# A change to a kernel

A Trainium2 kernel in raw Bass. Each change is traced through the code before it is run; then its result is given, and at the end why.

## The inputs

From the reference program:

~~~python
kernel_name = 'mk_gnn_ffn_d1_gnn_r64_161b16'
~~~

The reference program's inputs, by name, type and shape:

~~~text
x: float32 [10000, 512]
src: int32 [2500]
dst: int32 [2500]
L0_gnn_Wq: float32 [512, 512]
L0_gnn_Wk: float32 [512, 512]
L0_gnn_Wv: float32 [512, 512]
L0_gnn_Wo: float32 [512, 512]
L0_gnn_ln1_g: float32 [512]
L0_gnn_ln1_b: float32 [512]
L0_gnn_ln2_g: float32 [512]
L0_gnn_ln2_b: float32 [512]
L0_gnn_W1: float32 [512, 32]
L0_gnn_b1: float32 [32]
L0_gnn_W2: float32 [32, 512]
L0_gnn_b2: float32 [512]
L0_ffn_w_up: float32 [32, 512]
L0_ffn_w_down: float32 [512, 32]
~~~

## The kernel

This version passes the check below. Parts that the changes do not touch are left out, as marked.

~~~python
import concourse.bass as bass
from concourse import mybir
from contextlib import ExitStack
def gnn_ffn_kernel(nc, x, src, dst, Wq, Wk, Wv, Wo, ln1_g, ln1_b, ln2_g, ln2_b, W1, b1, W2, b2, w_up, w_down, out):
    F32, F32R, BF16, I32 = mybir.dt.float32, mybir.dt.float32r, mybir.dt.bfloat16, mybir.dt.int32
    ALU, ACT, AX = mybir.AluOpType, mybir.ActivationFunctionType, mybir.AxisListType
    P = 128
    N, D = x.shape
    E = src.shape[0]
    H, FF = 8, W1.shape[1]
    KC = D // P
    ROWS = 2 * P
    NODE_UNITS = -(-N // ROWS)
    LAST_BASE = N - ROWS
    EDGE_UNITS = -(-E // ROWS)
    ETILES = 2 * EDGE_UNITS
    EPAD = EDGE_UNITS * ROWS
    UNITS = NODE_UNITS + EDGE_UNITS
    EPS = 1e-5
    MAGIC = 1.5 * 2.0 ** 23
    NEG = -3.0e38
    SKIP = 1 << 20
    MSTEP0 = 4
    MLEN = 3
    M_ITERS = EDGE_UNITS
    NSTEP0 = MSTEP0 + MLEN * (M_ITERS + 1)
    SET_G = 11
    LO = 32
    HP = LO + H
    F_ITERS = (EDGE_UNITS - 2) // 2
# ... lines 31 to 33 left out
    sb = lambda shape, dt=F32: es.enter_context(nc.sbuf_tensor(f"sb{next(serial)}", shape, dt))
    ps = lambda: es.enter_context(nc.psum_tensor(f"bank{next(serial)}", [P, 512], F32))
    sem = lambda name: es.enter_context(nc.semaphore(name))
    two = lambda shape, dt=F32: [sb(shape, dt), sb(shape, dt)]
    with es:
# ... lines 39 to 41 left out
        w1_sb, w1g, wd_raw = sb([P, KC, FF]), sb([P, KC, 3, FF]), sb([P, KC, FF])
        g1_bc, g2_bc, bln2_bc = sb([P, D]), sb([P, D]), sb([P, D])
        g1_col, bln1_col, b1_col, c1_col = sb([P, KC]), sb([P, KC]), sb([3 * FF, 1]), sb([3 * FF, 1])
        w2e = sb([3 * FF + 2, D], F32R)
# ... lines 46 to 52 left out
        headsel, headexp = sb([P, KC, HP]), sb([HP, KC, P], F32R)
        xin, xb, x1, res = (two([P, 2, D]) for _ in range(4))
        xn, xg1, s, sg, um, qm = (sb([P, 2, D]) for _ in range(6))
        junk = sb([P, 4, D], BF16)
        w2f, wu_raw, wu_t, w2lo = qm[0:3 * FF + 1, 0, :], qm[0:FF, 1, :], sg[0:FF, 0, :], sg[:, 1, :]
        brow = um[3 * FF:3 * FF + 1, 0, :]
        hexp = [x1[j][0:HP, 0, :].rearrange("h (k c) -> h k c", k=KC) for j in range(2)]
        xT, xqT = sb([P, KC, ROWS]), sb([P, KC, ROWS], BF16)
        hTe = two([3 * FF + 2, ROWS], F32R)
        hfull = sb([2 * FF, ROWS])
        q2, q2T = sb([P, 2, FF], BF16), sb([2 * FF, P], BF16)
        st, mv, tR, R, Rm = two([P, 2, 6]), two([P, 2, 2]), sb([P, 2]), two([P, 2]), two([P, 2])
        mvn = sb([P, 2])
        ssum, mneg, ss2, t2, r2 = two([P, 2]), two([P, 2]), two([P, 2]), sb([P, 2]), two([P, 2])
        xsum, m3neg, ss3, t3, r3 = two([P, 2]), two([P, 2]), two([P, 2]), sb([P, 2]), two([P, 2])
        am, amr, ainv, K, rs1 = sb([P, 2]), sb([P, 2]), sb([P, 2]), two([P, 2]), two([P, 2])
        h1, h2, h3 = (sb([P, 2, FF]) for _ in range(3))
        hmx, hmc, hinv, rs2 = sb([P, 2]), sb([P, 2]), sb([P, 2]), two([P, 2])
        eg = sb([P, 4, D])
        est, emv, etr, er, erm = sb([P, 4, 6]), sb([P, 4, 2]), sb([P, 4]), sb([P, 4]), sb([P, 4])
        emn = sb([P, 4])
        fr = sb([P, ETILES])
        hT = sb([P, 2, KC, ROWS])
        kq, prod, vS, wv = two([P, 2, ROWS]), sb([P, KC, ROWS]), sb([P, KC, ROWS]), two([P, ROWS])
        aT = sb([P, KC, EPAD + 1])
        dstrow_i = aT[0:HP, 0, :].bitcast(I32)
        mx, zz, dd, wc, rz = (sb([HP, ROWS + 1]), sb([HP, ROWS + 1]), sb([HP, 2, ROWS]), sb([HP, 2, ROWS]),
                              sb([HP, ROWS]))
        abf = dd
        ab = sb([HP, 2, ROWS], F32R)
        xg = [eg[:, 0:2, :], eg[:, 2:4, :]]
        y = hT[:, 0].rearrange("p k r -> p (k r)").rearrange("p (j d) -> p j d", j=2)
        aC = [hT[:, 1], wq_sb[:, :, 0:ROWS]]
        res_e = [t[:].rearrange("p k r -> p (k r)").rearrange("p (j d) -> p j d", j=2) for t in (prod, vS)]
        eidx, gidx, sidx = sb([P, 4], I32), two([P, 2], I32), two([P, 2], I32)
        TP, FB, SMQ, SMZ, EB = [ps(), ps()], [ps(), ps()], ps(), ps(), [ps(), ps()]
        wo_in, w_in, l_in, qkv_in, blo_in, set_v, set_g, set_pe, set_a = (sem(n) for n in ("wo_in", "w_in", "l_in", "qkv_in", "blo_in", "set_v", "set_g", "set_pe", "set_a"))
        xload = [sem("xload0"), sem("xload1")]
        odone = [sem("odone0"), sem("odone1")]
        sdone = [sem("sdone0"), sem("sdone1")]
        A_bn, A_mv, R_t, R_s = sem("A_bn"), sem("A_mv"), sem("R_t"), sem("R_s")
        xn_s, xg1_s, xb_s, hlo_s, lists_s = (sem(n) for n in ("xn_s", "xg1_s", "xb_s", "hlo_s", "lists_s"))
        xt_pe, xT_s, z_s, hT_s, f_s = (sem(n) for n in ("xt_pe", "xT_s", "z_s", "hT_s", "f_s"))
        s_s, mneg_s, sq2_s, t2_s, r2_s, sg_s = (sem(n) for n in (
            "s_s", "mneg_s", "sq2_s", "t2_s", "r2_s", "sg_s"))
        x1_s, m3neg_s, um_s, sq3_s, t3_s, r3_s = (sem(n) for n in (
            "x1_s", "m3neg_s", "um_s", "sq3_s", "t3_s", "r3_s"))
        F_c, K_s = sem("F_c"), sem("K_s")
        qm_s, xq_pe, xqT_s, up_s = sem("qm_s"), sem("xq_pe"), sem("xqT_s"), sem("up_s")
        G_c, G_d, q2_s, q2_pe, q2T_s, dn_s, res_s = (sem(n) for n in (
            "G_c", "G_d", "q2_s", "q2_pe", "q2T_s", "dn_s", "res_s"))
        egl, eb_s, emv_s, etr_s, er_s, eh_s = (sem(n) for n in ("egl", "eb_s", "emv_s", "etr_s", "er_s", "eh_s"))
        et_pe, hTe_s, qk_pe, kq_s, prod_s, e_pe = (sem(n) for n in ("et_pe", "eT_s", "qk_pe", "kq_s", "prod_s", "e_pe"))
        sm_c, dd_s, wc_s, abh_s, ab_s, v_pe, vS_s, bc_pe, wv_s, sc_s = (sem(n) for n in (
            "sm_c", "dd_s", "wc_s", "abh_s", "ab_s", "v_pe", "vS_s", "bc_pe", "wv_s", "sc_s"))
        xgl = [sem("xgl0"), sem("xgl1")]
        y_s, aC_s, o_pe = sem("y_s"), [sem("aC0_s"), sem("aC1_s")], sem("o_pe")
        eidx_s, gidx_s, sidx_s = sem("eidx_s"), sem("gidx_s"), sem("sidx_s")
        block = es.enter_context(nc.Block())
        def bc_rows(t, n):
            return t[:].unsqueeze(1).broadcast_to([P, n, D])
        def bc_last(t, n):
            return t[:].unsqueeze(2).broadcast_to([P, 2, n])
        def back(q, par, k):
            n = par - k
            return q + n // 2, n % 2
        def num(q, par):
            return 2 * q + par
        def at_least(eng, sm, value):
            if not (isinstance(value, int) and value <= 0):
                eng.wait_ge(sm, value)
        def m_step(h, r, t):
            c = MLEN * r + t
            return MSTEP0 // 2 + MLEN * h + c // 2, c % 2
        def live_at(step):
            return lambda k: 0 <= step - k < UNITS
        always = lambda k: True
        nothing = lambda: None
        @block.sync
        def _(sp):
# ... lines 133 to 135 left out
            def load(q, par, base):
                u = num(q, par)
                at_least(sp, xn_s, 2 * (u - 1))
                at_least(sp, xb_s, u - 1)
                sp.dma_start(xin[par][:], x[base, :].rearrange("(j p) d -> p j d", p=P)).then_inc(xload[par], 16)
            def store(q, par, lo):
                sp.wait_ge(res_s, 2 * num(q, par) + 2)
                for j in range(2):
                    sp.dma_start(out[lo(j), :], res[par][:, j, :]).then_inc(odone[par], 16)
# ... lines 145 to 147 left out
            load(0, 1, rows(0, 1))
            for t, v in ((w1_sb, mat(W1)), (g1_bc, ln1_g.partition_broadcast(P)), (g2_bc, ln2_g.partition_broadcast(P)),
                         (bln2_bc, ln2_b.partition_broadcast(P)), (g1_col, col(ln1_g)), (bln1_col, col(ln1_b)),
                         (wd_raw, mat(w_down)), (wu_raw, w_up)):
# ... lines 152 to 173 left out
            for step in range(MSTEP0):
                q, par = divmod(step + 2, 2)
                load(q, par, rows(q, par))
                if step >= 3:
                    q, par = divmod(step - 3, 2)
                    store(q, par, orow(q, par))
            with sp.Fori(MSTEP0 // 2, NODE_UNITS // 2 - 2) as i:
# ... lines 181 to 189 left out
            def load_aT(k):
                if k > 1:
                    sp.wait_ge(o_pe, 2 * (k - 1))
                sp.dma_start(aC[k % 2], aT[:, :, k * ROWS + 1:(k + 1) * ROWS + 1]).then_inc(aC_s[k % 2], 16)
# ... lines 194 to 197 left out
            for u in range(NODE_UNITS - 6, NODE_UNITS):
                q, par = divmod(u, 2)
                if u > NODE_UNITS - 6:
                    load_aT(u - (NODE_UNITS - 7))
# ... lines 202 to 209 left out
        def _(dve):
            V = nc.vector
            def edge_lists():
                dve.wait_ge(l_in, 16 * 7)
                V.tensor_tensor(sbias[:], dstrow_i[:, 1:EPAD + 1], dstrow_i[:, 0:EPAD], ALU.not_equal)
                V.tensor_tensor(notlast[:], nxt_i[:], dst_i[:], ALU.is_equal)
                V.tensor_scalar(gdst_i[:], dst_i[:], 0, None, ALU.max).then_inc(lists_s, 1)
                dve.wait_ge(lists_s, 1)
                V.memset(sbias[:, 0:1], 1.0)
                V.memset(aT[:, :, 0:1], 0.0).then_inc(sc_s, 4)
                V.tensor_scalar(notlast[:], notlast[:], float(SKIP), None, ALU.mult).then_inc(lists_s, 1)
                dve.wait_ge(lists_s, 2)
                V.tensor_scalar(sbias[:], sbias[:], NEG, None, ALU.mult)
                V.tensor_tensor(sct_i[:], notlast[:], gdst_i[:], ALU.add).then_inc(lists_s, 1)
            def stage_A(q, par):
                dve.wait_ge(xload[par], 16 * q + 16)
                for j in range(2):
                    V.bn_stats(st[par][:, j, :], xin[par][:, j, :]).then_inc(A_bn, 1)
            def aggregate(q, par):
                u = num(q, par)
                for j in range(2):
                    dve.wait_ge(A_bn, 2 * u + 1 + j)
                    dve.nop(nofuse=True)
                    V.bn_aggr(mv[par][:, j, :], st[par][:, j, :]).then_inc(A_mv, 1)
            def stage_A_edge(q, par, k):
                u = num(q, par)
                dve.wait_ge(xgl[par], 32 * (q - NODE_UNITS // 2) + 32)
                if not isinstance(k, int) or k > 0:
                    dve.wait_ge(xn_s, 2 * u)
                for j in range(2):
                    dve.wait_ge(o_pe, 2 * k + 1 + j)
                    V.scalar_tensor_tensor(y[:, j, :], xg[par][:, j, :], fr[:, bass.ds(2 * k + j, 1)], EB[j][:],
                                           ALU.mult, ALU.add).then_inc(y_s, 1)
                for j in range(2):
                    dve.wait_ge(y_s, 2 * k + 1 + j)
                    V.bn_stats(st[par][:, j, :], y[:, j, :]).then_inc(A_bn, 1)
            def stage_C(q, par, j):
                u = num(q, par)
                if j == 0:
                    dve.wait_ge(xg1_s, u + 1)
                    at_least(dve, sq2_s, 2 * u)
                dve.wait_ge(f_s, 2 * u + 1 + j)
                V.scalar_tensor_tensor(s[:, j, :], FB[j][:], 1.0, xg1[:, j, :], ALU.mult, ALU.add,
                                       accum_out=ssum[par][:, j:j + 1]).then_inc(s_s, 1)
            def s_mean(q, par):
                u = num(q, par)
                dve.wait_ge(s_s, 2 * u + 2)
                V.tensor_scalar(mneg[par][:], ssum[par][:], -1.0 / D, None, ALU.mult).then_inc(mneg_s, 1)
            def stage_D(q, par, j):
                u = num(q, par)
                if j == 0:
                    dve.wait_ge(mneg_s, u + 1)
                    at_least(dve, x1_s, 2 * u)
                V.scalar_tensor_tensor(sg[:, j, :], s[:, j, :], mneg[par][:, j:j + 1], g2_bc[:], ALU.add,
                                       ALU.mult).then_inc(sg_s, 1)
            def stage_E(q, par):
                u = num(q, par)
                dve.wait_ge(sg_s, 2 * u + 2)
                dve.wait_ge(r2_s, u + 1)
                dve.wait_ge(xb_s, u + 1)
                at_least(dve, res_s, 2 * (u - 1))
                for j in range(2):
                    V.scalar_tensor_tensor(x1[par][:, j, :], sg[:, j, :], r2[par][:, j:j + 1], xb[par][:, j, :],
                                           ALU.mult, ALU.add, accum_out=xsum[par][:, j:j + 1]).then_inc(x1_s, 1)
            def x1_mean(q, par):
                u = num(q, par)
                dve.wait_ge(x1_s, 2 * u + 2)
                V.tensor_scalar(m3neg[par][:], xsum[par][:], -1.0 / D, None, ALU.mult).then_inc(m3neg_s, 1)
            def stage_F1(q, par):
                u = num(q, par)
                dve.wait_ge(um_s, 2 * u + 2)
                V.tensor_reduce(am[:], um[:], AX.X, ALU.max, apply_absolute_value=True).then_inc(F_c, 1)
            def stage_F2(q, par, n):
                u = num(q, par)
                dve.wait_ge(F_c, 4 * u + n)
                if n == 1:
                    dve.wait_ge(r3_s, u + 1)
                    V.tensor_tensor(amr[:], am[:], r3[par][:], ALU.mult).then_inc(F_c, 1)
                elif n == 2:
                    V.tensor_scalar(amr[:], amr[:], EPS, None, ALU.max).then_inc(F_c, 1)
# ... lines 290 to 292 left out
                else:
                    V.scalar_tensor_tensor(K[par][:], ainv[:], 127.0, r3[par][:], ALU.mult, ALU.mult).then_inc(K_s, 1)
            def stage_G(q, par, n):
                u = num(q, par)
# ... lines 297 to 316 left out
                else:
                    dve.wait_ge(G_d, u + 1)
                    at_least(dve, q2_pe, u)
                    V.tensor_scalar(q2[:], h1[:], MAGIC, MAGIC, ALU.add, ALU.subtract).then_inc(q2_s, 1)
            def stage_H(q, par, edge):
                u = num(q, par)
                if edge:
                    at_least(dve, sidx_s, u - NODE_UNITS)
                else:
                    at_least(dve, odone[par], 32 * q)
                dest = (res_e if edge else res)[par]
                for j in range(2):
                    dve.wait_ge(dn_s, 2 * u + 1 + j)
                    V.scalar_tensor_tensor(dest[:, j, :], FB[j][:], rs2[par][:, j:j + 1], x1[par][:, j, :],
                                           ALU.mult, ALU.add).then_inc(res_s, 1)
            def hidden_low(q, par):
                u = num(q, par)
                dve.wait_ge(hT_s, 2 * u + 2)
                V.tensor_tensor(hTe[par][FF:2 * FF, :], hfull[FF:, :], hTe[par][FF:2 * FF, :].bitcast(F32),
                                ALU.subtract).then_inc(hlo_s, 1)
            def step(q, par, live=always, k=None, edge_result=False, gaps={}):
                gap = lambda name: gaps.get(name, nothing)()
                unit = lambda n: back(q, par, n)
                run = lambda n, stage, *a: stage(*unit(n), *a) if live(n) else None
                if k is None:
                    run(0, stage_A)
                    gap("stats")
                    run(4, stage_H, edge_result)
                    run(0, aggregate)
                else:
                    run(0, stage_A_edge, k)
                    run(0, aggregate)
                    run(4, stage_H, edge_result)
                gap("A")
                run(2, stage_E)
                run(1, hidden_low)
                run(2, x1_mean)
                gap("E")
                for n in (1, 2, 3):
                    run(3, stage_G, n)
                run(1, stage_C, 0)
                run(3, stage_G, 4)
                run(1, stage_C, 1)
                run(3, stage_G, 5)
                run(1, s_mean)
                run(3, stage_G, 6)
                gap("G6")
                run(3, stage_G, 7)
                gap("G7")
                run(3, stage_G, 8)
                run(2, stage_F1)
                gap("F1")
                run(1, stage_D, 0)
                run(2, stage_F2, 1)
                run(1, stage_D, 1)
                for n in (2, 3, 4):
                    run(2, stage_F2, n)
            def edge_stats(i):
                dve.wait_ge(egl, 64 * i + 64)
                for j in range(4):
                    V.bn_stats(est[:, j, :], eg[:, j, :]).then_inc(eb_s, 1)
                for j in range(4):
                    dve.wait_ge(eb_s, 4 * i + 1 + j)
                    dve.nop(nofuse=True)
                    V.bn_aggr(emv[:, j, :], est[:, j, :]).then_inc(emv_s, 1)
            def edge_exponents(i):
                c = 5 * i
                sbw = sbias[:, bass.ds(i * ROWS, ROWS)]
                e = SMZ[0:HP, 0:ROWS]
                dve.wait_ge(e_pe, i + 1)
                at_least(dve, ab_s, i)
                V.tensor_tensor_scan(mx[:, 1:], sbw, e, mx[:, 0:1], ALU.add, ALU.max).then_inc(sm_c, 1)
                dve.wait_ge(sm_c, c + 1)
                V.tensor_tensor(dd[:, 0, :], e, mx[:, 1:], ALU.subtract).then_inc(dd_s, 1)
                V.tensor_tensor(dd[:, 1, :], mx[:, 0:ROWS], mx[:, 1:], ALU.subtract).then_inc(sm_c, 1)
                dve.wait_ge(sm_c, c + 2)
                V.tensor_tensor(dd[:, 1, :], dd[:, 1, :], sbw, ALU.min).then_inc(dd_s, 1)
                V.tensor_copy(mx[:, 0:1], mx[:, ROWS:ROWS + 1])
            def edge_weights(i):
                c = 5 * i
                dve.wait_ge(wc_s, i + 1)
                V.tensor_tensor_scan(zz[:, 1:], wc[:, 1, :], wc[:, 0, :], zz[:, 0:1], ALU.mult,
                                     ALU.add).then_inc(sm_c, 1)
                dve.wait_ge(sm_c, c + 3)
                V.reciprocal(rz[:], zz[:, 1:])
                V.tensor_tensor(wc[:, 1, :], wc[:, 1, :], zz[:, 0:ROWS], ALU.mult).then_inc(sm_c, 1)
                dve.wait_ge(sm_c, c + 4)
                V.tensor_copy(zz[:, 0:1], zz[:, ROWS:ROWS + 1])
                V.tensor_tensor(abf[:], wc[:], rz[:].unsqueeze(1).broadcast_to([HP, 2, ROWS]),
                                ALU.mult).then_inc(sm_c, 1)
            def edge_low(i):
                dve.wait_ge(abh_s, i + 1)
                V.tensor_tensor(ab[LO:, :, :], abf[LO:, :, :], ab[LO:, :, :].bitcast(F32),
                                ALU.subtract).then_inc(ab_s, 1)
            def edge_weigh(i, m):
                dve.wait_ge(vS_s, 2 * i + 1 + m // 2)
                dve.wait_ge(bc_pe, 4 * i + 1 + m)
                V.tensor_tensor(wv[m % 2][:], EB[m % 2][:, 0:ROWS], vS[:, m, :], ALU.mult).then_inc(wv_s, 1)
            def edge_scan(i, m):
                dve.wait_ge(wv_s, 4 * i + 1 + m)
                V.tensor_tensor_scan(aT[:, m, bass.ds(i * ROWS + 1, ROWS)], EB[m % 2][:, ROWS:2 * ROWS], wv[m % 2][:],
                                     aT[:, m, bass.ds(i * ROWS, 1)], ALU.mult, ALU.add).then_inc(sc_s, 1)
# ... lines 419 to 470 left out
            for t in range(1, MSTEP0):
                step(*divmod(t, 2), live_at(t), gaps={"A": edge_lists if t == 1 else nothing})
            def m_body(h, r, first=False, last=False):
                i = 2 * h + r
                now = lambda f, *a: nothing if last else lambda: f(i, *a)
                before = lambda f, *a: nothing if first else lambda: f(i - 1, *a)
                seq = lambda *fs: lambda: [f() for f in fs]
                step(*m_step(h, r, 0), gaps={"E": now(edge_stats), "F1": before(edge_exponents)})
                step(*m_step(h, r, 1), gaps={"E": before(edge_weights), "F1": before(edge_low)})
                step(*m_step(h, r, 2), gaps={"stats": before(edge_weigh, 0), "A": before(edge_scan, 0),
                                             "E": seq(before(edge_weigh, 1), before(edge_weigh, 2),
                                                      before(edge_scan, 1), before(edge_scan, 2)),
                                             "G6": before(edge_weigh, 3), "G7": before(edge_scan, 3)})
            m_body(0, 0, first=True)
            m_body(0, 1)
# ... lines 486 to 489 left out
            for t in range(NSTEP0, NODE_UNITS):
                step(*divmod(t, 2))
            for t in range(NODE_UNITS, NODE_UNITS + 4):
                step(*divmod(t, 2), k=t - NODE_UNITS)
            with dve.Fori(2, F_ITERS) as i:
                for par in range(2):
                    step(NODE_UNITS // 2 + i, par, k=2 * i + par, edge_result=True)
            for t in range(UNITS - 2, UNITS + 4):
                step(*divmod(t, 2), live_at(t), k=t - NODE_UNITS, edge_result=True)
        @block.scalar
        def _(act):
            A = nc.scalar
            def normalise(q, par, edge):
                u = num(q, par)
                act.wait_ge(R_s, u + 1)
                at_least(act, xg1_s, u)
                at_least(act, xt_pe, 2 * u)
                rows = y if edge else xin[par]
                for j in range(2):
                    A.activation(xn[:, j, :], rows[:, j, :], ACT.Identity, bias=Rm[par][:, j:j + 1],
                                 scale=R[par][:, j:j + 1]).then_inc(xn_s, 1)
            def quantise(q, par):
                u = num(q, par)
                act.wait_ge(K_s, u + 1)
                at_least(act, xq_pe, 2 * u)
                for j in range(2):
                    A.activation(qm[:, j, :], um[:, j, :], ACT.Identity, bias=posmagic[:],
                                 scale=K[par][:, j:j + 1]).then_inc(qm_s, 1)
            def evict_xqT(q, par):
                u = num(q, par)
                at_least(act, up_s, u)
                for b in range(2):
                    act.wait_ge(xq_pe, 2 * u + 1 + b)
                    A.activation(xqT[:, 2 * b:2 * b + 2, :].rearrange("p k r -> p (k r)"), TP[b][:], ACT.Identity,
                                 bias=negmagic[:]).then_inc(xqT_s, 1)
            def square_s(q, par):
                u = num(q, par)
                act.wait_ge(mneg_s, u + 1)
                for j in range(2):
                    A.activation(junk[:, j, :], s[:, j, :], ACT.Square, bias=mneg[par][:, j:j + 1],
                                 accum_out=ss2[par][:, j:j + 1]).then_inc(sq2_s, 1)
            def centre_x1(q, par):
                u = num(q, par)
                act.wait_ge(m3neg_s, u + 1)
                for j in range(2):
                    A.activation(um[:, j, :], x1[par][:, j, :], ACT.Identity,
                                 bias=m3neg[par][:, j:j + 1]).then_inc(um_s, 1)
            def square_x1(q, par):
                act.wait_ge(m3neg_s, num(q, par) + 1)
                for j in range(2):
                    A.activation(junk[:, 2 + j, :], x1[par][:, j, :], ACT.Square, bias=m3neg[par][:, j:j + 1],
                                 accum_out=ss3[par][:, j:j + 1]).then_inc(sq3_s, 1)
            def evict_xT(q, par):
                u = num(q, par)
                at_least(act, z_s, u)
                for b in range(2):
                    act.wait_ge(xt_pe, 2 * u + 1 + b)
                    A.activation(xT[:, 2 * b:2 * b + 2, :].rearrange("p k r -> p (k r)"), TP[b][:],
                                 ACT.Copy).then_inc(xT_s, 1)
            def evict_q2T(q, par):
                act.wait_ge(q2_pe, num(q, par) + 1)
                at_least(act, dn_s, 2 * num(q, par))
                A.activation(q2T[:], SMQ[0:2 * FF, 64:64 + P // 2].bitcast(BF16), ACT.Copy).then_inc(q2T_s, 1)
            def relu(q, par):
                u = num(q, par)
                act.wait_ge(z_s, u + 1)
                at_least(act, f_s, 2 * (u - 1))
                at_least(act, hlo_s, u)
                A.activation(hTe[par][0:3 * FF, :], SMZ[0:3 * FF, 0:ROWS], ACT.Relu, bias=c1_col[:]).then_inc(hT_s, 1)
                A.activation(hfull[FF:, :], SMZ[FF:2 * FF, 0:ROWS], ACT.Relu, bias=c1_col[FF:2 * FF]).then_inc(hT_s, 1)
            def step(q, par, live=always, edge=False, gaps={}):
                gap = lambda name: gaps.get(name, nothing)()
                run = lambda n, stage, *a: stage(*back(q, par, n), *a) if live(n) else None
                gap("start")
                run(1, relu)
                gap("relu")
                run(3, evict_xqT)
                run(0, normalise, edge)
                gap("xn")
                run(2, square_x1)
                gap("sq3")
                run(2, centre_x1)
                gap("um")
                run(0, evict_xT)
                gap("xT")
                run(3, evict_q2T)
                gap("q2T")
                run(1, square_s)
                gap("sq2")
                run(2, quantise)
                gap("qm")
            def edge_norm(i):
                act.wait_ge(er_s, i + 1)
                for j in range(4):
                    A.activation(eg[:, j, :], eg[:, j, :], ACT.Identity, bias=erm[:, j:j + 1],
                                 scale=er[:, j:j + 1]).then_inc(eh_s, 1)
            def edge_hT(i, r):
                act.wait_ge(et_pe, 4 * i + 1 + r)
                A.activation(hT[:, r // 2, 2 * (r % 2):2 * (r % 2) + 2, :].rearrange("p k r -> p (k r)"),
                             EB[r % 2][:], ACT.Copy).then_inc(hTe_s, 1)
            def edge_kq(i, m):
                act.wait_ge(qk_pe, 4 * i + 1 + m)
                at_least(act, prod_s, 4 * i - 1 + m)
                A.activation(kq[m % 2][:].rearrange("p s r -> p (s r)"), EB[m % 2][:], ACT.Copy).then_inc(kq_s, 1)
            def edge_v(i, r):
                act.wait_ge(v_pe, 2 * i + 1 + r)
                A.activation(vS[:, 2 * r:2 * r + 2, :].rearrange("p k r -> p (k r)"), EB[r][:],
                             ACT.Copy).then_inc(vS_s, 1)
            def edge_exp(i):
                act.wait_ge(dd_s, 2 * i + 2)
                A.activation(wc[:].rearrange("p s r -> p (s r)"), dd[:].rearrange("p s r -> p (s r)"), ACT.Exp,
                             scale=float(D // H) ** -0.5).then_inc(wc_s, 1)
            def edge_high(i):
                act.wait_ge(sm_c, 5 * i + 5)
                at_least(act, bc_pe, 4 * i)
                A.activation(ab[:].rearrange("p s r -> p (s r)"), abf[:].rearrange("p s r -> p (s r)"),
                             ACT.Copy).then_inc(abh_s, 1)
            def weights():
                act.wait_ge(set_pe, 2)
                A.activation(wupT[:].rearrange("p k f -> p (k f)"), TP[0][:, 0:KC * FF // 2].bitcast(BF16), ACT.Copy)
                A.activation(wdT[:], TP[1][0:2 * FF, 0:D // 2].bitcast(BF16), ACT.Copy).then_inc(set_a, 1)
            for t in range(MSTEP0):
                step(*divmod(t, 2), live_at(t), gaps={"xn": weights if t == 0 else nothing})
            def m_body(h, r, first=False, last=False):
                i = 2 * h + r
                now = lambda f, *a: nothing if last else lambda: f(i, *a)
                before = lambda f, *a: nothing if first else lambda: f(i - 1, *a)
                seq = lambda *fs: lambda: [f() for f in fs]
                step(*m_step(h, r, 0), gaps={"start": before(edge_kq, 3), "um": before(edge_v, 0), "xT": now(edge_norm),
                                             "sq2": before(edge_v, 1), "qm": before(edge_exp)})
                step(*m_step(h, r, 1), gaps={"relu": seq(now(edge_hT, 0), now(edge_hT, 1)),
                                             "xn": seq(now(edge_hT, 2), now(edge_hT, 3)), "sq3": before(edge_high),
                                             "q2T": now(edge_kq, 0), "qm": now(edge_kq, 1)})
                step(*m_step(h, r, 2), gaps={"xT": now(edge_kq, 2)})
            m_body(0, 0, first=True)
            m_body(0, 1)
            with act.Fori(1, M_ITERS // 2) as h:
                m_body(h, 0)
                m_body(h, 1)
            m_body(M_ITERS // 2, 0, last=True)
            for t in range(NSTEP0, NODE_UNITS):
                step(*divmod(t, 2))
            with act.Fori(NODE_UNITS // 2, UNITS // 2) as i:
                for par in range(2):
                    step(i, par, edge=True)
            for t in range(UNITS, UNITS + 3):
                step(*divmod(t, 2), live_at(t))
        @block.gpsimd
        def _(pool):
            G = nc.gpsimd
            G.memset(ident[:], 0.0)
            G.memset(headsel[:], 0.0)
            for t in hexp:
                G.memset(t, 1.0)
            G.memset(posmagic[:], MAGIC).then_inc(set_g, 1)
            done = iter(range(1, SET_G))
            def select(t, compare_op, fill, base, pattern, channel_multiplier):
                pool.wait_ge(set_g, next(done))
                G.affine_select(out=t, in_=t, compare_op=compare_op, fill=fill, base=base, pattern=pattern,
                                channel_multiplier=channel_multiplier).then_inc(set_g, 1)
            select(ident[:], ALU.not_equal, 1.0, 0, [[-1, P]], 1)
            half = P // 2
            for r in range(2):
                for c in (0, LO):
                    select(headsel[r * half:(r + 1) * half, :, c:c + H], ALU.not_equal, 1.0, -r, [[-2, KC], [1, H]], 0)
            for c, t in enumerate(hexp):
                select(t, ALU.is_ge, 0.0, half * c * LO, [[P, KC], [1, P]], -half)
                select(t, ALU.is_ge, 0.0, half - 1 - half * c * LO, [[-P, KC], [-1, P]], half)
            pool.wait_ge(set_g, next(done))
            G.tensor_copy(ident_bf[:], ident[:]).then_inc(set_g, 1)
            def rows_scale(q, par, node):
                u = num(q, par)
                pool.wait_ge(A_mv, 2 * u + 2)
                pool.nop(nofuse=True)
                if node:
                    G.tensor_scalar(tR[:], mv[par][:, :, 1], 1.0 + EPS, EPS * EPS, ALU.mult, ALU.add).then_inc(R_t, 1)
                else:
                    G.tensor_scalar(tR[:], mv[par][:, :, 1], 1.0, EPS, ALU.mult, ALU.add).then_inc(R_t, 1)
                G.tensor_scalar(mvn[:], mv[par][:, :, 0], -1.0, 0.0, ALU.mult, ALU.add)
                pool.wait_ge(R_t, 2 * u + 1)
                G.tensor_tensor(R[par][:], tR[:], neghalf[:, 0:2], ALU.pow).then_inc(R_t, 1)
                pool.wait_ge(R_t, 2 * u + 2)
                G.tensor_tensor(Rm[par][:], mvn[:], R[par][:], ALU.mult).then_inc(R_s, 1)
            def add_b(q, par, rows):
                u = num(q, par)
                at_least(pool, x1_s, 2 * (u - 1))
                G.tensor_tensor(xb[par][:], rows[par][:], bc_rows(bln2_bc, 2), ALU.add).then_inc(xb_s, 1)
            def s_scale(q, par):
                u = num(q, par)
                pool.wait_ge(sq2_s, 2 * u + 2)
                pool.nop(nofuse=True)
                G.tensor_scalar(t2[:], ss2[par][:], 1.0 / D, EPS, ALU.mult, ALU.add).then_inc(t2_s, 1)
                pool.wait_ge(t2_s, u + 1)
                G.tensor_tensor(r2[par][:], t2[:], neghalf[:, 0:2], ALU.pow).then_inc(r2_s, 1)
            def gain1(q, par):
                u = num(q, par)
                pool.wait_ge(xn_s, 2 * u + 2)
                at_least(pool, s_s, 2 * u)
                G.tensor_tensor(xg1[:], xn[:], bc_rows(g1_bc, 2), ALU.mult).then_inc(xg1_s, 1)
            def x1_scale(q, par):
                u = num(q, par)
                pool.wait_ge(sq3_s, 2 * u + 2)
                pool.nop(nofuse=True)
                G.tensor_scalar(t3[:], ss3[par][:], 1.0 / D, EPS, ALU.mult, ALU.add).then_inc(t3_s, 1)
                pool.wait_ge(t3_s, u + 1)
                G.tensor_tensor(r3[par][:], t3[:], neghalf[:, 0:2], ALU.pow).then_inc(r3_s, 1)
            def step(q, par, live=always, k=None, gaps={}):
                gap = lambda name: gaps.get(name, nothing)()
                run = lambda n, stage, *a: stage(*back(q, par, n), *a) if live(n) else None
                gap("start")
                run(1, gain1)
                run(2, s_scale)
                run(0, rows_scale, k is None)
                gap("R")
                run(1, add_b, xin if k is None or k == 0 else xg)
                gap("b")
                run(2, x1_scale)
                gap("r3")
            def gather_edges(i):
                at_least(pool, et_pe, 4 * i)
                G.tensor_copy(eidx[:, 0:2], src_i[:, bass.ds(2 * i, 2)])
                G.tensor_copy(eidx[:, 2:4], gdst_i[:, bass.ds(2 * i, 2)]).then_inc(eidx_s, 1)
                pool.wait_ge(eidx_s, i + 1)
                pool.nop(nofuse=True)
                for t in range(4):
                    G.indirect_dma_start(eg[:, t, :], None, x[:, :],
                                         bass.IndirectOffsetOnAxis(ap=eidx[:, t:t + 1], axis=0)).then_inc(egl, 16)
            def edge_scale(i):
                pool.wait_ge(emv_s, 4 * i + 4)
                pool.nop(nofuse=True)
                G.tensor_scalar(emn[:], emv[:, :, 0], -1.0, 0.0, ALU.mult, ALU.add)
                G.tensor_scalar(etr[:], emv[:, :, 1], 1.0, EPS, ALU.mult, ALU.add).then_inc(etr_s, 1)
                pool.wait_ge(etr_s, 2 * i + 1)
                G.tensor_tensor(er[:], etr[:], neghalf[:], ALU.pow).then_inc(etr_s, 1)
                pool.wait_ge(etr_s, 2 * i + 2)
                G.tensor_copy(fr[:, bass.ds(2 * i, 2)], er[:, 2:4])
                G.tensor_tensor(erm[:], emn[:], er[:], ALU.mult).then_inc(er_s, 1)
            def edge_prod(i, m):
                pool.wait_ge(kq_s, 4 * i + 1 + m)
                at_least(pool, e_pe, i)
                G.tensor_tensor(prod[:, m, :], kq[m % 2][:, 0, :], kq[m % 2][:, 1, :], ALU.mult).then_inc(prod_s, 1)
            def gather_dst(par, k):
                G.tensor_copy(gidx[par][:], gdst_i[:, bass.ds(2 * k, 2)]).then_inc(gidx_s, 1)
                pool.wait_ge(gidx_s, k + 1)
                pool.nop(nofuse=True)
                for j in range(2):
                    G.indirect_dma_start(xg[par][:, j, :], None, x[:, :],
                                         bass.IndirectOffsetOnAxis(ap=gidx[par][:, j:j + 1], axis=0)
                                         ).then_inc(xgl[par], 16)
            def scatter(h, par):
                k = 2 * h + par
                pool.wait_ge(res_s, 2 * (NODE_UNITS + k) + 2)
                at_least(pool, sdone[1 - par], 32 * (h + par))
                G.tensor_copy(sidx[par][:], sct_i[:, bass.ds(2 * k, 2)]).then_inc(sidx_s, 1)
                pool.wait_ge(sidx_s, k + 1)
                pool.nop(nofuse=True)
                for j in range(2):
                    G.indirect_dma_start(out[:, :], bass.IndirectOffsetOnAxis(ap=sidx[par][:, j:j + 1], axis=0),
                                         res_e[par][:, j, :], None, bounds_check=N - 1,
                                         oob_is_err=False).then_inc(sdone[par], 16)
            pool.wait_ge(set_v, 4)
            step(0, 0, live_at(0))
            pool.wait_ge(set_v, 16)
            for t in range(1, MSTEP0):
                step(*divmod(t, 2), live_at(t))
            pool.wait_ge(lists_s, 3)
            gather_edges(0)
            def m_body(h, r, first=False, last=False, more=True):
                i = 2 * h + r
                now = lambda f, *a: nothing if last else lambda: f(i, *a)
                before = lambda f, *a: nothing if first else lambda: f(i - 1, *a)
                seq = lambda *fs: lambda: [f() for f in fs]
                step(*m_step(h, r, 0), gaps={"R": before(edge_prod, 2), "b": before(edge_prod, 3)})
                step(*m_step(h, r, 1), gaps={"start": now(edge_scale), "r3": now(edge_prod, 0)})
                step(*m_step(h, r, 2), gaps={"r3": seq((lambda: gather_edges(i + 1)) if more else nothing,
                                                       now(edge_prod, 1))})
            m_body(0, 0, first=True)
            m_body(0, 1)
            with pool.Fori(1, M_ITERS // 2 - 1) as h:
                m_body(h, 0)
                m_body(h, 1)
            m_body(M_ITERS // 2 - 1, 0)
            m_body(M_ITERS // 2 - 1, 1, more=False)
            m_body(M_ITERS // 2, 0, last=True, more=False)
            pool.wait_ge(et_pe, 4 * M_ITERS)
            gather_dst(0, 0)
            gather_dst(1, 1)
            for t in range(NSTEP0, NODE_UNITS):
                step(*divmod(t, 2))
            NH = NODE_UNITS // 2
            for k in range(EDGE_UNITS + 4):
                h, par = divmod(k, 2)
                def write():
                    if k == 4:
                        pool.wait_ge(odone[0], 32 * (NODE_UNITS // 2))
                        pool.wait_ge(odone[1], 32 * (NODE_UNITS // 2))
                    if k >= 4:
                        scatter(h - 2, par)
                def gather():
                    if 1 <= k < EDGE_UNITS - 1:
                        pool.wait_ge(xb_s, NODE_UNITS + k)
                        gather_dst(1 - par, k + 1)
                step(NH + h, par, live_at(NODE_UNITS + k), k=k, gaps={"b": gather, "r3": write})
            for par in range(2):
                pool.wait_ge(sdone[par], 32 * (EDGE_UNITS // 2))
        @block.tensor
        def _(pe):
            T = nc.tensor
# ... lines 798 to 814 left out
            def transpose_rows(rows, count):
                for b in range(2):
                    yield b
                    for kk in range(2):
                        k = 2 * b + kk
                        for j in range(2):
                            last = T.transpose(TP[b][:, kk * ROWS + j * P:kk * ROWS + (j + 1) * P],
                                               rows[:, j, k * P:(k + 1) * P], ident[:])
                    last.then_inc(count, 1)
            def transpose_xq(q, par):
                u = num(q, par)
                pe.wait_ge(qm_s, 2 * u + 2)
                for b in transpose_rows(qm, xq_pe):
                    pe.wait_ge(xT_s, 2 * min_unit(u + 2) + 1 + b)
            def up(q, par):
                u = num(q, par)
                pe.wait_ge(xqT_s, 2 * u + 2)
                at_least(pe, q2T_s, u)
                for j in range(2):
                    for k in range(KC):
                        last = T.matmul(SMQ[:, j * FF:(j + 1) * FF], xqT[:, k, j * P:(j + 1) * P], wupT[:, k, :],
                                        start=(k == 0), stop=(k == KC - 1))
                last.then_inc(up_s, 1)
            def transpose_x(q, par, quant):
                u = num(q, par)
                pe.wait_ge(xn_s, 2 * u + 2)
                for b in transpose_rows(xn, xt_pe):
                    if quant:
                        pe.wait_ge(xqT_s, 2 * (u - 3) + 1 + b)
                    else:
                        at_least(pe, xT_s, 2 * (u - 1) + 1 + b)
            def transpose_q2(q, par):
                u = num(q, par)
                pe.wait_ge(q2_s, u + 1)
                pe.nop(nofuse=True)
                T.transpose(SMQ[0:2 * FF, 64:64 + P // 2].bitcast(BF16), q2[:].rearrange("p j f -> p (j f)"),
                            ident_bf[:]).then_inc(q2_pe, 1)
            def hidden(q, par, scores):
                u = num(q, par)
                pe.wait_ge(xT_s, 2 * u + 2)
                at_least(pe, hT_s, 2 * u)
                if scores is not None:
                    pe.wait_ge(sm_c, 5 * scores + 2)
                for k in range(KC):
                    last = T.matmul(SMZ[0:3 * FF, 0:ROWS], w1g[:, k, :, :].rearrange("p c f -> p (c f)"), xT[:, k, :],
                                    start=(k == 0), stop=(k == KC - 1))
                last.then_inc(z_s, 1)
            def down(q, par):
                u = num(q, par)
                pe.wait_ge(q2T_s, u + 1)
                pe.wait_ge(s_s, 2 * min_unit(u + 2) + 2)
                for j in range(2):
                    T.matmul(FB[j][:], q2T[j * FF:(j + 1) * FF, :], wdT[j * FF:(j + 1) * FF, :], start=True,
                             stop=True).then_inc(dn_s, 1)
            def ffn(q, par, after_down):
                u = num(q, par)
                pe.wait_ge(hlo_s, u + 1)
                for j in range(2):
                    if after_down:
                        pe.wait_ge(res_s, 2 * (u - 3) + 1 + j)
                    else:
                        at_least(pe, s_s, 2 * (u - 1) + 1 + j)
                    T.matmul(FB[j][:], hTe[par][:, j * P:(j + 1) * P], w2e[:], start=True, stop=True).then_inc(f_s, 1)
            def min_unit(u):
                return min(u, UNITS - 1) if isinstance(u, int) else u
            def step(q, par, live=always, scores=None, gaps={}):
                gap = lambda name: gaps.get(name, nothing)()
                run = lambda n, stage, *a: stage(*back(q, par, n), *a) if live(n) else None
                run(1, hidden, scores)
                gap("z")
                run(3, transpose_xq)
                gap("xqT")
                run(3, up)
                gap("up")
                run(1, ffn, live(4))
                gap("f")
                run(0, transpose_x, live(3))
                gap("xT")
                run(3, transpose_q2)
                gap("q2T")
                run(3, down)
                gap("down")
            def edge_transpose(i, r):
                side, b = divmod(r, 2)
                pe.wait_ge(eh_s, 4 * i + (2 if side == 0 else 4))
                if r < 2:
# ... lines 901 to 909 left out
            def edge_qk(i, m, first):
                if m == 0:
                    pe.wait_ge(hTe_s, 4 * i + 4)
                elif m >= 2 and first:
                    pe.wait_ge(kq_s, 4 * i - 1 + m)
                elif m >= 2:
                    pe.wait_ge(sc_s, 4 * i + 1 + m)
                for side, w in ((0, wk_sb), (1, wq_sb)):
                    for k in range(KC):
                        last = T.matmul(EB[m % 2][:, side * ROWS:(side + 1) * ROWS], w[:, k, m * P:(m + 1) * P],
                                        hT[:, side, k, :], start=(k == 0), stop=(k == KC - 1))
                last.then_inc(qk_pe, 1)
            def edge_scores(g, q, par):
                pe.wait_ge(prod_s, 4 * g + 4)
                pe.wait_ge(hT_s, 2 * num(q, par))
                for m in range(KC):
                    last = T.matmul(SMZ[0:HP, 0:ROWS], headsel[:, m, :], prod[:, m, :], start=(m == 0), stop=(m == KC - 1))
                last.then_inc(e_pe, 1)
            def edge_v(g, r):
                pe.wait_ge(kq_s, 4 * g + 3 + r)
                for mm in range(2):
                    m = 2 * r + mm
                    for k in range(KC):
                        last = T.matmul(EB[r][:, mm * ROWS:(mm + 1) * ROWS], wv_sb[:, k, m * P:(m + 1) * P],
                                        hT[:, 0, k, :], start=(k == 0), stop=(k == KC - 1))
                last.then_inc(v_pe, 1)
            def edge_broadcast(g, m, last):
                if m == 0:
                    pe.wait_ge(ab_s, g + 1)
                if m < 2 and last:
                    pe.wait_ge(vS_s, 2 * g + 1 + m)
                elif m < 2:
                    pe.wait_ge(kq_s, 4 * g + 5 + m)
                else:
                    pe.wait_ge(sc_s, 4 * g + 3 + m)
                T.matmul(EB[m % 2][:], headexp[:, m, :], ab[:].rearrange("h s r -> h (s r)"), start=True,
                         stop=True).then_inc(bc_pe, 1)
            def edge_output(h, par, j):
                k = num(h, par)
                if j == 0:
                    pe.wait_ge(aC_s[par], 16 * h + 16)
                at_least(pe, y_s, 2 * (k - 1) + 1 + j)
                for c in range(KC):
                    last = T.matmul(EB[j][:], aC[par][:, c, j * P:(j + 1) * P], wo_sb[:, c, :], start=(c == 0),
                                    stop=(c == KC - 1))
                last.then_inc(o_pe, 1)
            def output_gaps(h, par):
                return {"xqT": lambda: edge_output(h, par, 0), "xT": lambda: edge_output(h, par, 1)}
            for t in range(MSTEP0):
                step(*divmod(t, 2), live_at(t), gaps={"up": (lambda: pe.wait_ge(blo_in, 16)) if t == 1 else nothing})
            def m_body(h, r, first=False, last=False):
                i = 2 * h + r
                now = lambda f, *a: nothing if last else lambda: f(i, *a)
                before = lambda f, *a: nothing if first else lambda: f(i - 1, *a)
                seq = lambda *fs: lambda: [f() for f in fs]
                step(*m_step(h, r, 0), gaps={"xqT": before(edge_v, 0), "xT": before(edge_scores, *m_step(h, r, 0)),
                                             "q2T": before(edge_v, 1)})
                step(*m_step(h, r, 1), scores=None if first else i - 1, gaps={
                    "z": seq(now(edge_transpose, 0), now(edge_transpose, 1)),
                    "xqT": seq(now(edge_transpose, 2), now(edge_transpose, 3)),
                    "xT": now(edge_qk, 0, first), "q2T": now(edge_qk, 1, first),
                    "down": before(edge_broadcast, 0, last)})
                step(*m_step(h, r, 2), gaps={
                    "xqT": before(edge_broadcast, 1, last), "up": before(edge_broadcast, 2, last),
                    "f": before(edge_broadcast, 3, last), "xT": now(edge_qk, 2, first), "q2T": now(edge_qk, 3, first)})
            m_body(0, 0, first=True)
            m_body(0, 1)
# ... lines 977 to 980 left out
            for t in range(NSTEP0, NODE_UNITS - 1):
                step(*divmod(t, 2))
            NH = NODE_UNITS // 2
            step(NH - 1, 1, gaps=dict(output_gaps(0, 0), z=lambda: pe.wait_ge(wo_in, 16)))
            with pe.Fori(0, F_ITERS) as i:
                for par in range(2):
                    step(NH + i, par, gaps=output_gaps(i + par, 1 - par))
            step(NH + F_ITERS, 0, gaps=output_gaps(F_ITERS, 1))
            for t in range(UNITS - 1, UNITS + 3):
                step(*divmod(t, 2), live_at(t))
_INS = ['x', 'src', 'dst', 'L0_gnn_Wq', 'L0_gnn_Wk', 'L0_gnn_Wv', 'L0_gnn_Wo', 'L0_gnn_ln1_g', 'L0_gnn_ln1_b',
        'L0_gnn_ln2_g', 'L0_gnn_ln2_b', 'L0_gnn_W1', 'L0_gnn_b1', 'L0_gnn_W2', 'L0_gnn_b2', 'L0_ffn_w_up',
        'L0_ffn_w_down']
def kernel(**inputs):
# ... lines 995 to 1000 left out
    for name in _INS:
        a = _np.ascontiguousarray(inputs[name])
        arrays[f"in_{name}_dram"] = a
        args.append(nc.dram_tensor(f"in_{name}_dram", a.shape, _mybir.dt.from_np(a.dtype), kind="ExternalInput").ap())
    args.append(nc.dram_tensor("out_dram", inputs['x'].shape, _mybir.dt.from_np(_np.dtype('float32')),
# ... lines 1006 to 1010 left out
~~~

## The check

Each version is built for the chip and then run in the instruction-level simulator with its race detector on. The run must end, and the outputs must be finite and agree with the reference within bounds. A version can fail by a data race, a semaphore race, a deadlock, NaN or inf, wrong values, a read of memory that it has not written, or a refusal by the build. The simulator fills memory that was never written with NaN and refuses most reads of bytes that still belong to an earlier tile. The race detector takes semaphore waits and drains, with what follows from them, as order. Queue order serves between TensorE's matmuls and transposes, except in the row-tile case below; on another engine it does not order a compute instruction's write after an earlier compute instruction's read, whatever the distance. It also counts as data races, when nothing orders them, two engines on one PSUM bank and 32-partition quadrant, reads included; two matmuls from different row tiles of one tiling mode into one bank and quadrant; and two Pool instructions in which different Q7 cores both read or both write the same 16 partitions, the cores being counted from each operand's start partition. A wait on an engine's compute instruction covers its earlier compute instructions. Most reads of SBUF or PSUM bytes last written under another tensor's name are refused, padding included.

## Change 1, to the kernel above

~~~diff
--- before.py
+++ after.py
@@ -95,6 +95,7 @@
         xt_pe, xT_s, z_s, hT_s, f_s = (sem(n) for n in ("xt_pe", "xT_s", "z_s", "hT_s", "f_s"))
         s_s, mneg_s, sq2_s, t2_s, r2_s, sg_s = (sem(n) for n in (
             "s_s", "mneg_s", "sq2_s", "t2_s", "r2_s", "sg_s"))
+        sgc_s = sem("sgc_s")
         x1_s, m3neg_s, um_s, sq3_s, t3_s, r3_s = (sem(n) for n in (
             "x1_s", "m3neg_s", "um_s", "sq3_s", "t3_s", "r3_s"))
         F_c, K_s = sem("F_c"), sem("K_s")
@@ -248,6 +249,7 @@
                 if j == 0:
                     dve.wait_ge(xg1_s, u + 1)
                     at_least(dve, sq2_s, 2 * u)
+                    at_least(dve, sg_s, 2 * u)
                 dve.wait_ge(f_s, 2 * u + 1 + j)
                 V.scalar_tensor_tensor(s[:, j, :], FB[j][:], 1.0, xg1[:, j, :], ALU.mult, ALU.add,
                                        accum_out=ssum[par][:, j:j + 1]).then_inc(s_s, 1)
@@ -368,7 +370,8 @@
                 gap("F1")
                 run(1, stage_D, 0)
                 run(2, stage_F2, 1)
-                run(1, stage_D, 1)
+                if k is not None:
+                    run(1, stage_D, 1)
                 for n in (2, 3, 4):
                     run(2, stage_F2, n)
             def edge_stats(i):
@@ -534,6 +537,11 @@
                 for j in range(2):
                     A.activation(um[:, j, :], x1[par][:, j, :], ACT.Identity,
                                  bias=m3neg[par][:, j:j + 1]).then_inc(um_s, 1)
+            def centre_s(q, par):
+                u = num(q, par)
+                act.wait_ge(mneg_s, u + 1)
+                at_least(act, x1_s, 2 * u)
+                A.activation(sg[:, 1, :], s[:, 1, :], ACT.Identity, bias=mneg[par][:, 1:2]).then_inc(sgc_s, 1)
             def square_x1(q, par):
                 act.wait_ge(m3neg_s, num(q, par) + 1)
                 for j in range(2):
@@ -574,6 +582,8 @@
                 gap("xT")
                 run(3, evict_q2T)
                 gap("q2T")
+                if not edge:
+                    run(1, centre_s)
                 run(1, square_s)
                 gap("sq2")
                 run(2, quantise)
@@ -633,7 +643,7 @@
                 for par in range(2):
                     step(i, par, edge=True)
             for t in range(UNITS, UNITS + 3):
-                step(*divmod(t, 2), live_at(t))
+                step(*divmod(t, 2), live_at(t), edge=True)
         @block.gpsimd
         def _(pool):
             G = nc.gpsimd
@@ -686,6 +696,9 @@
                 pool.wait_ge(xn_s, 2 * u + 2)
                 at_least(pool, s_s, 2 * u)
                 G.tensor_tensor(xg1[:], xn[:], bc_rows(g1_bc, 2), ALU.mult).then_inc(xg1_s, 1)
+            def gain2(q, par):
+                pool.wait_ge(sgc_s, num(q, par) + 1)
+                G.tensor_tensor(sg[:, 1, :], sg[:, 1, :], g2_bc[:], ALU.mult).then_inc(sg_s, 1)
             def x1_scale(q, par):
                 u = num(q, par)
                 pool.wait_ge(sq3_s, 2 * u + 2)
@@ -696,7 +709,6 @@
             def step(q, par, live=always, k=None, gaps={}):
                 gap = lambda name: gaps.get(name, nothing)()
                 run = lambda n, stage, *a: stage(*back(q, par, n), *a) if live(n) else None
-                gap("start")
                 run(1, gain1)
                 run(2, s_scale)
                 run(0, rows_scale, k is None)
@@ -704,6 +716,9 @@
                 run(1, add_b, xin if k is None or k == 0 else xg)
                 gap("b")
                 run(2, x1_scale)
+                gap("x1")
+                if k is None:
+                    run(1, gain2)
                 gap("r3")
             def gather_edges(i):
                 at_least(pool, et_pe, 4 * i)
@@ -759,8 +774,9 @@
                 now = lambda f, *a: nothing if last else lambda: f(i, *a)
                 before = lambda f, *a: nothing if first else lambda: f(i - 1, *a)
                 seq = lambda *fs: lambda: [f() for f in fs]
-                step(*m_step(h, r, 0), gaps={"R": before(edge_prod, 2), "b": before(edge_prod, 3)})
-                step(*m_step(h, r, 1), gaps={"start": now(edge_scale), "r3": now(edge_prod, 0)})
+                step(*m_step(h, r, 0), gaps={"R": before(edge_prod, 2), "b": before(edge_prod, 3),
+                                             "x1": now(edge_scale)})
+                step(*m_step(h, r, 1), gaps={"r3": now(edge_prod, 0)})
                 step(*m_step(h, r, 2), gaps={"r3": seq((lambda: gather_edges(i + 1)) if more else nothing,
                                                        now(edge_prod, 1))})
             m_body(0, 0, first=True)
~~~

### Trace

1. Hunks in order.
- New semaphore `sgc_s`.
- `stage_C` (DVE): for j == 0 an added wait `at_least(dve, sg_s, 2 * u)`.
- DVE `step`: `stage_D(…, 1)` runs only when `k is not None`.
- ACT: new `centre_s`, reading `s[:, 1, :]` and `mneg[par][:, 1:2]`, writing `sg[:, 1, :]`, incrementing `sgc_s`.
- ACT `step`: `centre_s` placed after gap "q2T" and before `square_s`, when not `edge`.
- ACT tail `range(UNITS, UNITS + 3)` gets `edge=True`.
- Pool: new `gain2`, in place on `sg[:, 1, :]` with `g2_bc`, incrementing `sg_s`.
- Pool `step`: gap "start" removed; gap "x1" and `gain2` added after `x1_scale`, for `k is None`.
- Pool `m_body`: `edge_scale(i)` moves from the start of m_step 1 to gap "x1" of m_step 0.

2. Does each unit get its second half exactly once? In step t all three engines act on unit t-1. DVE passes k=None for t up to NODE_UNITS-1 and a number from t = NODE_UNITS. ACT has edge False up to NODE_UNITS-1 and True from NODE_UNITS through the tail. Pool has k=None in the start, `m_body` and `range(NSTEP0, NODE_UNITS)` steps, and a number afterwards. So units 0..NODE_UNITS-2 take ACT plus Pool. Unit NODE_UNITS-1, handled in step NODE_UNITS, takes DVE twice, as do all edge units. The tail's `edge=True` also reaches `run(0, normalise, edge)`, but `live_at(t)(0)` is false for t ≥ UNITS. No unit is missed or doubled; `sg_s` still gains two per unit.

3. `sg_s` now has two incrementing engines. Can a wait be met by the wrong increments? `stage_E(u)` waits for 2u+2. Unit 0 contributes DVE's `stage_D(0,0)` and Pool's `gain2(0)`, in either order, and value 2 needs both. An early increment of unit 1 would need `stage_D(1,0)` or `gain2(1)`. Both need `mneg_s` 2, hence `stage_C(1)`, which comes after `stage_E(0)` on DVE and itself waits `sg_s` 2. For a middle unit u=20, `stage_E` waits 42 and `stage_C(21,0)` waits 42, so no increment of unit 21 precedes 42. At the node/edge boundary the count is 2·NODE_UNITS after two DVE increments. Nobody waits on an odd value. Sums of increments with no mutual order are already used on `xgl`, where two DMAs make 32. Every wait has one possible set of increments.

4. Does the read of `s[:, 1, :]` and `mneg` by `centre_s` race with DVE? The producers are covered by `act.wait_ge(mneg_s, u + 1)`: `s_mean` itself waits `s_s` 2u+2. The next overwrite of `s` is `stage_C(u+1)`, which waits `sq2_s` 2(u+1); `square_s(u)` is issued after `centre_s(u)` on ACT, and the check says that a wait on an engine's instruction covers earlier ones. `mneg[par]` is rewritten two units later, behind the same wait. Closed for both operands.

5. What protects the ACT write of `sg[:, 1, :]`? The previous reader is `stage_E(u-1)`; `at_least(act, x1_s, 2 * u)` covers both of its instructions. The previous writer `gain2(u-1)` is below that same `stage_E` through `sg_s` ≥ 2u. For u=0 the bytes were `w2lo` in the setup, whose lines are left out. Before the change DVE overwrote them in `stage_D(0,1)` at t=1. Between `s_mean(0)` and that write stood no live stage with a useful wait: `stage_G` and `stage_F` are dead at t=1, `at_least(dve, x1_s, 0)` is skipped, and `mneg_s` is DVE's own. Whatever ordered the setup accesses was therefore known at `s_mean(0)`, apart from DVE's own accesses, which `mneg_s` covers. PE's `blo_in` wait before `ffn(0)` also lies on that chain. ACT inherits it all. At the boundary, `stage_D(NODE_UNITS-1, 1)` on DVE follows `stage_E(NODE_UNITS-2)`, so the last `gain2` is complete.

6. `gain2` operands: `sg` and `g2_bc` are fp32 in SBUF, legal for Pool, and all start at partition 0, so each Q7 core works on its own 16 partitions. `pool.wait_ge(sgc_s, …)` orders the read after ACT's write. Is `g2_bc` loaded by then? DVE's `stage_D(0,0)` read it with no added load wait after `s_mean(0)`, so the load was already ordered before `mneg_s`, and Pool has that through ACT. `stage_E(u)` reads the product after `sg_s` 2u+2. The in-place read and write happen in one elementwise instruction over identical patterns.

7. Deadlock in an ordinary step: Pool's `gain2(t-1)` waits for ACT in step t, which waits for DVE's `s_mean(t-1)` and for its own earlier stages. DVE up to there needs from Pool `xg1_s` t (`gain1`), `r2_s` t-1 (`s_scale`), `xb_s` t-1 and, for `sg_s` 2t-2, the previous step's `gain2(t-2)`, all issued before `gain2(t-1)`. ACT's `normalise(t)` needs `R_s` from `rows_scale(t)`, also earlier. `evict_q2T` needs PE `transpose_q2` and DVE `stage_G`; part of `stage_G` is left out, but its unit t-3 takes K and r3 from earlier steps. DVE's next `stage_E(t-1)` needs `gain2`, and Pool's next requirement on DVE comes after it. No cycle.

8. m_step 0: ACT's `edge_norm(i)` in gap "xT" precedes `centre_s` and waits `er_s` i+1. With the old placement, Pool would hold at `gain2` before `edge_scale`. The move puts `edge_scale(i)` in gap "x1", ahead of `gain2`. It waits `emv_s` 4i+4 from DVE `edge_stats(i)` in gap "E", after `x1_mean`. `x1_scale`, issued before it, needs `square_x1`, which ACT issues before gap "xT". PE `edge_scores` needs `prod_s` 4i, from Pool gaps "R" and "b", earlier still. Order holds.

9. m_step 1: ACT's `edge_kq(i, 0)` in gap "q2T" precedes `centre_s`, needing `prod_s` ≥ 4i-1, from m_step 0. `edge_prod(i, 0)` in "r3" after `gain2` is needed first by `edge_kq(i, 2)`, `prod_s` ≥ 4i+1, in m_step 2. `edge_kq(i, 1)` needs 4i only. m_step 2: `edge_kq(i, 2)` precedes `centre_s`, and its `edge_prod(i, 0)` came one step before. `edge_prod(i, 1)` after `gain2` serves `edge_kq(i, 3)`, at the next m_step 0 "start". `gather_edges(i+1)` waits `et_pe` 4i+4 from m_step 1. For i=0 the values are 1, 0 and -1, and the nonpositive ones are skipped. All dependencies run forward.

10. Does the earlier `edge_scale(i)` overwrite `er`, `erm`, `emn` or `etr` still in use? Its `emv_s` wait rests on `egl`, issued by `gather_edges(i)` after `et_pe` 4i, which rests on `eh_s` 4i, i.e. `edge_norm(i-1)` complete, itself behind `er_s` i. That order does not depend on the place in the step. The `fr` columns are distinct per i.

11. Values: ACT Identity with the per-partition bias gives s + mneg, the Trainium skill's ScalarE page describing `func(scale * in + bias)`, and its budget for identity is 1 ULP. Pool multiplies by `g2_bc`. The result matches the removed ADD then MULT.

12. Weighing: ownership, counts, both boundaries and the m_step waits close. The riskiest new access is ACT's write to `sg[:, 1, :]`, closed by `at_least(act, x1_s, 2 * u)`; the riskiest count is the shared `sg_s`, closed by the chain of `stage_E` and `stage_C`. The forecast is a pass, with small doubt left by the omitted setup lines.

Verdict before the run: it passes the check (chance of passing: 88 in 100).

### Result

The version passed the check.

## Why change 1 passed

A near version failed with a data race:

~~~text
RaceCondition: Single-core race (core 0)
WRITE(sb49) without proper synchronization with prior op WRITE(sb49) which is Activation instruction #1036, but this WRITE is only synchronized with Activation instructions through #1034.
Prior Instruction I-4419 : ACT Activation wait:S[x1_s]>=98 out=[dt.float32@sb49_set+512:[[1024, 128], [1, 512]]] in=[dt.float32@sb48_set+512:[[1024, 128], [1, 512]], dt.float32@sb73_set+1:[[2, 128], [1, 1]], 1, 0] func=ActivationFunctionType.Identity  update:S[sgc_s]++1
[cut]
~~~

From that version to this one:

~~~diff
--- before.py
+++ after.py
@@ -644,5 +644,5 @@
                     step(i, par, edge=True)
             for t in range(UNITS, UNITS + 3):
-                step(*divmod(t, 2), live_at(t))
+                step(*divmod(t, 2), live_at(t), edge=True)
         @block.gpsimd
         def _(pool):
~~~

The easiest place to break is the hand-over of `sg[:, 1, :]` from the ACT/Pool path back to DVE. DVE keeps its own `stage_D(…, 1)` whenever `k is not None`, which includes the tail steps from `UNITS - 2` on. ACT must therefore skip `centre_s` in exactly those steps. `if not edge:` does so only if every such step passes the flag, and the line that completes this is `step(*divmod(t, 2), live_at(t), edge=True)` in ACT's tail.

The near version's tail lacked that flag. At t = UNITS, `live_at(t)` still admits unit UNITS - 1, so ACT ran `centre_s` on it. The message's prior instruction fits: `wait:S[x1_s]>=98` is `2 * u` for u = 49, writing `sb49` at offset 512 and incrementing `sgc_s`. The message does not name the unsynchronised later write, but the printed code leaves only DVE's `stage_D` on half 1 of the same unit, the other writer of those bytes in the tail. No wait in `stage_D` covers `centre_s` of its own unit, and Pool issues no `gain2` there.

The rule, from the check's race detector, is that two writes to the same bytes by different engines need an order through semaphores. For units up to NODE_UNITS - 2 that order is `sgc_s`, then `sg_s`. With the flag set, each half has one path per unit, and `at_least(act, x1_s, 2 * u)` orders ACT's write after the previous unit's reads.

The trace in hindsight. The forecast was right. Step 2 decided it: it matched the three engines' conditions unit by unit, and its "edge … True from NODE_UNITS through the tail" is the fact that separates the near version. It also saw that the flag cannot alter `normalise` there. Steps 4 and 5 close the read and write of ACT's new instruction, and step 8 the `edge_scale` move. Step 5's account of the `w2lo` setup accesses, including the `blo_in` chain, and step 7's of `stage_G` rested partly on left-out lines; the pass settles those doubts for the simulator only. A run on the chip: not run.

To carry over. When one half of a stage moves to other engines under a mode flag, check in every loop, drain steps included, that all the engines choose the same path for the same unit.
